# Attention layer: marking of absent edges moved one step earlier with a third mark buffer, and the row-sum pass writing its discarded output into spent memory

A Trainium2 kernel in raw Bass, reviewed for correctness before it was run.

## The reference

~~~python
import numpy as np
import jax
import jax.numpy as jnp
def _softmax(x, axis=-1):
    return jax.nn.softmax(x, axis=axis)
def _gelu(x):
    return jax.nn.gelu(x, approximate=True)
def _silu(x):
    return jax.nn.silu(x)
def _sigmoid(x):
    return jax.nn.sigmoid(x)
def _layernorm(x, axis=-1, eps=1e-5):
    m = jnp.mean(x, axis=axis, keepdims=True)
    v = jnp.var(x, axis=axis, keepdims=True)
    return (x - m) / jnp.sqrt(v + eps)
def _scatter_add(tgt, idx, src, axis=0):
    return tgt.at[idx].add(src)
def _segment_sum(src, seg, n):
    return jax.ops.segment_sum(src, seg, n)
kernel_name = 'mk_adj_resnorm_d2_adj_256_1b742d'
def setup_inputs(seed: int = 0):
    np.random.seed(seed)
    _w = jnp.asarray
    def _rec_inputs():
        import jax
        import jax.numpy as jnp
        _gk = jax.random.key(seed)
        x = -0.0005207 + 1.001 * jax.random.normal(jax.random.fold_in(_gk, 1), (8192, 256), jnp.float32)
        _a = jax.random.bernoulli(jax.random.fold_in(_gk, 2), 0.00390625, (8192, 8192))
        _af = _a.astype(jnp.float32)
        _af = _af * jax.random.uniform(jax.random.fold_in(_gk, 3), (8192, 8192), jnp.float32, 0.05, 0.999999)
        adj = _af
        return x, adj
    x, adj = _rec_inputs()
    def _L0_gnn_setup():
        import jax, jax.numpy as jnp
        import numpy as np
        N = 8192
        D = 256
        DENSITY = 0.02
        key = jax.random.key(seed)
        k1, k2, k3, k4 = jax.random.split(key, 4)
        inputs = jax.random.normal(k1, (N, D), dtype=jnp.float32)
        vals = jax.random.uniform(k2, (N, N), dtype=jnp.float32, minval=0.1, maxval=1.0)
        mask = jax.random.uniform(k3, (N, N), dtype=jnp.float32) < DENSITY
        adj = jnp.where(mask, vals, 0.0)
        H_v = 0.1 * jax.random.normal(k4, (D, 1), dtype=jnp.float32)
        return {'inputs': inputs, 'adj': adj, 'H_v': H_v}
    _L0_gnn_all = _L0_gnn_setup()
    _L0_gnn_in = {k: v for k, v in _L0_gnn_all.items() if k in ('H_v', )}
    del _L0_gnn_all
    def _L1_gnn_setup():
        import jax, jax.numpy as jnp
        import numpy as np
        N = 8192
        D_IN = 256
        D_OUT = 256
        key = jax.random.key(seed)
        k1, k2, k3 = jax.random.split(key, 3)
        x = jax.random.normal(k1, (N, D_IN), dtype=jnp.float32)
        adj = jax.random.uniform(k2, (N, N), dtype=jnp.float32)
        W = jax.random.normal(k3, (D_OUT, D_IN), dtype=jnp.float32) * (1.0 / np.sqrt(D_IN))
        return {'x': x, 'adj': adj, 'W': W}
    _L1_gnn_all = _L1_gnn_setup()
    _L1_gnn_in = {k: v for k, v in _L1_gnn_all.items() if k in ('W', )}
    del _L1_gnn_all
    return {
        "x": x,
        "adj": adj,
        "L0_gnn_H_v": _L0_gnn_in["H_v"],
        "L1_gnn_W": _L1_gnn_in["W"],
    }
def reference(x, adj, L0_gnn_H_v, L1_gnn_W):
    import jax
    import jax.numpy as jnp
    def _L0_gnn_ref(inputs, adj, H_v):
        import jax, jax.numpy as jnp
        import numpy as np
        N = 8192
        D = 256
        DENSITY = 0.02
        scores = jnp.squeeze(inputs @ H_v, -1)
        mask = adj != 0.0
        logits = adj * scores[None, :]
        neg = jnp.asarray(jnp.finfo(logits.dtype).min, logits.dtype)
        logits = jnp.where(mask, logits, neg)
        m = jnp.max(logits, axis=1, keepdims=True)
        e = jnp.where(mask, jnp.exp(logits - m), 0.0)
        s = jnp.sum(e, axis=1, keepdims=True)
        weights = e / jnp.where(s > 0, s, 1.0)
        return weights @ inputs
    def _L1_gnn_ref(x, adj, W):
        import jax, jax.numpy as jnp
        import numpy as np
        N = 8192
        D_IN = 256
        D_OUT = 256
        A_hat = adj + jnp.eye(adj.shape[0], dtype=adj.dtype)
        d_inv_sqrt = jnp.sum(A_hat, axis=1) ** (-0.5)
        A_norm = d_inv_sqrt[:, None] * A_hat * d_inv_sqrt[None, :]
        support = x @ W.T
        out = A_norm @ support
        return jax.nn.relu(out)
    x = _layernorm(x + _L0_gnn_ref(x, adj, L0_gnn_H_v), axis=-1)
    x = _layernorm(x + _L1_gnn_ref(x, adj, L1_gnn_W), axis=-1)
    return x
_drawn_inputs = setup_inputs
def setup_inputs(seed=0):
    import zlib
    import numpy as np
    out = dict(_drawn_inputs(seed))
    spreads = {}
    factors = {}
    for name, (base, spread) in spreads.items():
        noise = np.random.default_rng([zlib.crc32(name.encode()), seed]).standard_normal(out[name].shape)
        drawn = base * np.exp(spread * noise) if base else spread * noise
        out[name] = jnp.asarray(drawn.astype(out[name].dtype))
    for name, factor in factors.items():
        out[name] = (out[name] * factor).astype(out[name].dtype)
    return out
~~~

## The kernel before

This version passed the check below.

Parts that the change does not touch are left out, as marked.

~~~python
from contextlib import ExitStack
import math
import concourse.bass as bass
from concourse import mybir
ALU = mybir.AluOpType
ACT = mybir.ActivationFunctionType
F32 = mybir.dt.float32
F16 = mybir.dt.float16
BF16 = mybir.dt.bfloat16
I32 = mybir.dt.int32
AX_X = mybir.AxisListType.X
P = 128
N = 8192
D = 256
NB = N // P
GROUP = 1024
TILES = GROUP // P
STEPS = N // GROUP
LOAD = 2048
LOADS = N // LOAD
SLOTS = 3
RING = 4
QUARTERS = 4
QUARTER = NB // QUARTERS
EPS = 1e-5
MASKED = -(2.0 ** 100)
EXP_SHIFT = 15.0 * math.log(2.0)
EARLY = 2
X_TOP = 2.0 ** 14
ROW = D + 4
def value(r, off):
    return SLOTS * r + off
def ahead(off, t, k, steps):
    more, k = divmod(k + steps, STEPS)
    return off + more, does(t, more), k
def does(t, lag):
    return t is None or 0 <= t + lag < NB
def graph_network(nc, x, adj, h_v, w, out):
    scores_row = nc.dram_tensor("scores_row", (NB, P), F32).ap()
    y_rows = nc.dram_tensor("y_rows", (N, ROW), F32).ap()
    x1_rows = nc.dram_tensor("x1_rows", (N, ROW), F32).ap()
    with ExitStack() as ctx:
        ident = ctx.enter_context(nc.sbuf_tensor("ident", [P, P], F32))
        least_sum = ctx.enter_context(nc.sbuf_tensor("least_sum", [P, 1], F32))
        attention_layer(nc, x, adj, h_v, scores_row, y_rows, ident, least_sum)
        convolution_layer(nc, adj, w, y_rows, x1_rows, out, ident, least_sum)
def attention_layer(nc, x, adj, h_v, scores_row, y_rows, ident, least_sum):
    MARK_AHEAD, SCALE_AHEAD, MASK_AHEAD, EXP_AHEAD, PARTS_AHEAD, DMA_AHEAD, PE_AHEAD = \
        17, 16, 15, 6, 4, 3, 2
    HIGH_BY_DVE = [7]
    LOW_BY_DVE = [3, 7]
    with ExitStack() as ctx:
        def sb(name, shape, dt):
            return ctx.enter_context(nc.sbuf_tensor(name, shape, dt))
        def sem(name):
            return ctx.enter_context(nc.semaphore(name))
        x_parts = sb("x_parts", [P, NB, 2, D], F16)
        scores = sb("scores", [P, N], F32)
        logits = sb("logits", [P, SLOTS, N], F32)
        absent = sb("absent", [P, 2, GROUP], BF16)
        unused = sb("unused", [P, GROUP], BF16)
        high = sb("high", [P, 2, GROUP], F16)
        wT_hi = sb("wT_hi", [P, RING, GROUP], F16)
        wT_lo = sb("wT_lo", [P, RING, GROUP], F16)
        y = sb("y", [P, SLOTS, ROW], F32)
        step_max = sb("step_max", [P, SLOTS, STEPS], F32)
        step_exp_sum = sb("step_exp_sum", [P, SLOTS, STEPS], F32)
        step_adj_sum = sb("step_adj_sum", [P, SLOTS, STEPS], F32)
        row_max = sb("row_max", [P, SLOTS], F32)
        exp_bias = sb("exp_bias", [P, SLOTS], F32)
        present = sb("present", [P, SLOTS], F32)
        adj_sum = sb("adj_sum", [P, SLOTS], F32)
        exp_sum = sb("exp_sum", [P, SLOTS], F32)
        exp_inv = sb("exp_inv", [P, SLOTS], F32)
        factor = sb("factor", [P, SLOTS], F32)
        carrier = sb("carrier", [P, 2], F32)
        stats = sb("stats", [P, 6], F32)
        mean_var = sb("mean_var", [P, 2], F32)
        x_all = logits[:, 1:3, :].rearrange("p a (t d) -> p (a t) d", d=D)
        early = wT_lo[:, :, :].rearrange("p a j -> p (a j)").bitcast(F32)
        h_row = early[:, 0:D]
        score_cols = early[:, D:D + NB]
        score_rows = early[0:NB, 2 * D:2 * D + P]
        ones = early[0:1, 3 * D:3 * D + P]
        squares = sb("squares", [P, QUARTERS], F32)
        top = sb("top", [P, 1], F32)
        small = sb("small", [1, 8], F32)
        gains = sb("gains", [P, 2], F32)
        turned = [ctx.enter_context(nc.psum_tensor(f"turned{i}", [P, GROUP], F32)) for i in range(2)]
        acc = [ctx.enter_context(nc.psum_tensor(f"acc{i}", [P, 2 * D], F32)) for i in range(SLOTS)]
# ... lines 91 to 113 left out
        marked = sem("marked")
        adj_summed = sem("adj_summed")
        scaled = sem("scaled")
        masked = sem("masked")
        max_found = sem("max_found")
        bias_ready = sem("bias_ready")
        exp_done = sem("exp_done")
        high_by_act = sem("high_by_act")
        high_by_dve = sem("high_by_dve")
        low_by_pool = sem("low_by_pool")
        low_by_dve = sem("low_by_dve")
        dma_turned = [sem(f"dma_turned{i}") for i in range(RING)]
        carried = sem("carried")
        pe_turned = sem("pe_turned")
        hi_ready = sem("hi_ready")
        lo_ready = sem("lo_ready")
        multiplied = sem("multiplied")
        least_started = sem("least_started")
        tail = sem("tail")
        slots_free = sem("slots_free")
        y_ready = sem("y_ready")
        y_stored = sem("y_stored")
        y_free = sem("y_free")
        TAIL_STEPS = 7
        PAIRS = STEPS // 2
        HIGH_BY_ACT = [k for k in range(1, STEPS, 2) if k not in HIGH_BY_DVE]
        LOW_BY_POOL = [k for k in range(1, STEPS, 2) if k not in LOW_BY_DVE]
        def periods(eng, period):
            for t in (-3, -2, -1, 0):
                period(0, t, t)
            with eng.Fori(0, 20) as r:
                for off in (1, 2, 3):
                    period(r, off, None)
            for t in (61, 62, 63, 64):
                period(0, t, t)
        def static_below(r, g, n):
            return isinstance(r, int) and g < n
        def await_dma_turned(eng, r, off, k):
            eng.wait_ge(dma_turned[k % RING], 32 * (2 * value(r, off) + k // RING + 1))
        def low_place(off, k):
            return logits[:, off % SLOTS, k * GROUP:k * GROUP + GROUP // 2].bitcast(F16)
        def await_part(eng, by_dve, dve_steps, by_other, other_steps, r, off, k):
            ready, steps = (by_dve, dve_steps) if k in dve_steps else (by_other, other_steps)
            eng.wait_ge(ready, len(steps) * value(r, off) + steps.index(k) + 1)
        def make_high(eng, r, off, k):
            n = PAIRS * value(r, off) + k // 2
            if not static_below(r, n, 2):
                await_dma_turned(eng, r, off + (k - 4) // STEPS, (k - 4) % STEPS)
            eng.wait_ge(exp_done, STEPS * value(r, off) + k + 1)
            return (high[:, k // 2 % 2, :], logits[:, off % SLOTS, k * GROUP:(k + 1) * GROUP])
        def subtract_high(eng, r, off, k):
            await_part(eng, high_by_dve, HIGH_BY_DVE, high_by_act, HIGH_BY_ACT, r, off, k)
            return eng.tensor_tensor(low_place(off, k),
                                     logits[:, off % SLOTS, k * GROUP:(k + 1) * GROUP],
                                     high[:, k // 2 % 2, :], ALU.subtract)
        block = ctx.enter_context(nc.Block())
        @block.sync
        def _(sp):
            sp.sem_inc(y_free, SLOTS)
            def load(r, off, c):
                sp.dma_start(logits[:, off % SLOTS, c * LOAD:(c + 1) * LOAD],
                             adj[bass.ds(value(r, off) * P, P), c * LOAD:(c + 1) * LOAD]
                             ).then_inc(loaded[(off % SLOTS) * LOADS + c], 16)
            def prepare():
                sp.dma_start(h_row, h_v.rearrange("d a -> a d").to_broadcast((P, D))
                             ).then_inc(h_in, 16)
# ... lines 180 to 197 left out
            def store(r, off):
                sp.wait_ge(y_ready, value(r, off) + 1)
                sp.sem_inc(carried, 1)
                sp.dma_start(y_rows[bass.ds(value(r, off) * P, P), :],
                             y[:, off % SLOTS, :]).then_inc(y_stored, 16)
            def turn(r, off, k):
                await_part(sp, low_by_dve, LOW_BY_DVE, low_by_pool, LOW_BY_POOL, r, off, k)
                sp.sem_inc(carried, 1)
                g = STEPS * value(r, off) + k
                if not static_below(r, g, RING):
                    sp.wait_ge(multiplied, g - RING + 1)
                    sp.sem_inc(carried, 1)
                for to, of in ((wT_hi, high[:, k // 2 % 2, :]), (wT_lo, low_place(off, k))):
                    sp.dma_start_transpose(to[:, k % RING, :].rearrange("p (t i) -> p t i", i=P), of
                                           ).then_inc(dma_turned[k % RING], 16)
            def period(r, off, t):
                if t == -3:
                    prepare()
                for k in range(STEPS):
                    o, there, kk = ahead(off, t, k, DMA_AHEAD)
                    if there and kk % 2 == 1:
                        turn(r, o, kk)
                    if k == 1 and does(t, 0):
                        sp.wait_ge(y_free, value(r, off) + 1)
                        sp.sem_inc(carried, 1)
                        sp.dma_start(y[:, off % SLOTS, 0:D], x[bass.ds(value(r, off) * P, P), :]
                                     ).then_inc(x_loaded[off % SLOTS], 16)
                    if k % 2 == 0 and does(t, 0) and does(t, SLOTS):
                        sp.wait_ge(pe_turned, PAIRS * value(r, off) + k // 2 + 1)
                        sp.sem_inc(carried, 1)
                        await_dma_turned(sp, r, off, k + 1)
                        sp.sem_inc(carried, 1)
                        load(r, off + SLOTS, k // 2)
                    if k == 7 and does(t, -1):
                        store(r, off - 1)
                if does(t, -1):
                    sp.wait_ge(y_stored, 16 * value(r, off))
                    sp.sem_inc(y_free, 1)
            periods(sp, period)
        @block.gpsimd
        def _(pool):
            pool.memset(ident[:, :], 0.0).then_inc(ident_zero, 1)
            pool.wait_ge(ident_zero, 1)
            pool.affine_select(out=ident[:, :], in_=ident[:, :], compare_op=ALU.not_equal, fill=1.0,
                               base=0, pattern=[[-1, P]], channel_multiplier=1).then_inc(ident_ready, 1)
            def period(r, off, t):
                for k in range(STEPS):
                    o, there, _ = ahead(off, t, k, SCALE_AHEAD)
                    if there:
                        part = logits[:, o % SLOTS, k * GROUP:(k + 1) * GROUP]
                        if t == -2 and k % 2 == 0:
                            pool.wait_ge(scores_in[k // 2], 16)
                        pool.wait_ge(marked, STEPS * value(r, o) + k + 1)
                        pool.wait_ge(adj_summed, STEPS * value(r, o) + k + 1)
                        pool.tensor_tensor(part, part, scores[:, k * GROUP:(k + 1) * GROUP],
                                           ALU.mult).then_inc(scaled, 1)
                    o, there, kk = ahead(off, t, k, PARTS_AHEAD)
                    if there and kk in LOW_BY_POOL:
                        subtract_high(pool, r, o, kk).then_inc(low_by_pool, 1)
            periods(pool, period)
        @block.scalar
        def _(act):
            for q in range(QUARTERS):
                act.wait_ge(x_in[q], 16)
                rows = slice(q * QUARTER, (q + 1) * QUARTER)
                act.activation(x_parts[:, rows, 0, :], x_all[:, rows, :], ACT.Square,
                               accum_out=squares[:, q:q + 1]).then_inc(squared, 1)
            act.wait_ge(bound_ready, 1)
            act.activation(small[:, 2:3], small[:, 1:2], ACT.Sqrt).then_inc(rooted, 1)
            def x_high_part(q):
                rows = slice(q * QUARTER, (q + 1) * QUARTER)
                if q == 0:
                    act.wait_ge(gains_ready, 1)
                act.activation(x_parts[:, rows, 0, :], x_all[:, rows, :], ACT.Copy,
                               scale=gains[:, 0:1]).then_inc(x_high, 1)
            def sum_adj(r, off, k):
                u, g = off % SLOTS, STEPS * value(r, off) + k
                if k % 2 == 0:
                    act.wait_ge(loaded[u * LOADS + k // 2], 16 * (r + off // SLOTS + 1))
                if not static_below(r, g, 1):
                    act.wait_ge(adj_summed, g)
                act.activation(unused[:, :], logits[:, u, k * GROUP:(k + 1) * GROUP], ACT.Identity,
                               accum_out=step_adj_sum[:, u, k:k + 1]).then_inc(adj_summed, 1)
            def exponentiate(r, off, k):
                u = off % SLOTS
                part = logits[:, u, k * GROUP:(k + 1) * GROUP]
                if k == 0:
                    act.wait_ge(bias_ready, value(r, off) + 1)
                    act.wait_ge(slots_free, value(r, off) + 1)
                act.activation(part, part, ACT.Exp, bias=exp_bias[:, u:u + 1],
                               accum_out=step_exp_sum[:, u, k:k + 1]).then_inc(exp_done, 1)
            def high_from_psum(r, off, k):
                g = STEPS * value(r, off) + k
                act.wait_ge(pe_turned, PAIRS * value(r, off) + k // 2 + 1)
                if not static_below(r, g, RING):
                    act.wait_ge(multiplied, g - RING + 1)
                act.activation(wT_hi[:, k % RING, :], turned[k // 2 % 2][:, :],
                               ACT.Copy).then_inc(hi_ready, 1)
            def period(r, off, t):
                for k in range(STEPS):
                    o, there, kk = ahead(off, t, k, MARK_AHEAD)
                    if there:
                        sum_adj(r, o, kk)
                    if t == -2 and k % 2 == 1:
                        x_high_part(k // 2)
                    o, there, kk = ahead(off, t, k, PE_AHEAD)
                    if there and kk % 2 == 0:
                        high_from_psum(r, o, kk)
                    o, there, kk = ahead(off, t, k, PARTS_AHEAD)
                    if there and kk in HIGH_BY_ACT:
                        to, of = make_high(act, r, o, kk)
                        act.activation(to, of, ACT.Copy).then_inc(high_by_act, 1)
                    o, there, kk = ahead(off, t, k, EXP_AHEAD)
                    if there:
                        exponentiate(r, o, kk)
            periods(act, period)
        @block.vector
        def _(dve):
            dve.sem_inc(slots_free, SLOTS)
            dve.memset(least_sum[:, :], 3.0e38).then_inc(least_started, 1)
            dve.memset(ones, 1.0)
            links = [0]
            def then(ins):
                links[0] += 1
                ins.then_inc(chain, 1)
                dve.wait_ge(chain, links[0])
            dve.wait_ge(h_in, 16)
            for t in range(NB):
                if t % QUARTER == 0:
# ... lines 327 to 334 left out
            dve.wait_ge(scores_turn, 1)
            dve.tensor_copy(score_rows, scores_turned[0:NB, 0:P]).then_inc(score_rows_ready, 1)
            dve.wait_ge(top_turn, 1)
            then(dve.tensor_reduce(small[:, 0:1], top_turned[0:1, :], AX_X, ALU.max))
            dve.tensor_scalar(small[:, 1:2], small[:, 0:1], 2.0 ** -100, None, ALU.max
                              ).then_inc(bound_ready, 1)
            dve.wait_ge(rooted, 1)
            then(dve.tensor_scalar(small[:, 3:4].bitcast(I32), small[:, 2:3].bitcast(I32),
                                   0x7F800000, None, ALU.bitwise_and))
            then(dve.reciprocal(small[:, 4:5], small[:, 3:4]))
            dve.tensor_scalar(small[:, 7:8], small[:, 3:4], 1.0 / X_TOP, None, ALU.mult)
            dve.tensor_scalar(small[:, 6:7], small[:, 4:5], X_TOP, None, ALU.mult
                              ).then_inc(gain_pair, 1)
            dve.wait_ge(gain_spread, 1)
            dve.tensor_copy(gains[:, :], spread).then_inc(gains_ready, 1)
            dve.wait_ge(gains_ready, 1)
            def x_low_part(q):
                dve.wait_ge(x_high, q + 1)
                rows = slice(q * QUARTER, (q + 1) * QUARTER)
                dve.scalar_tensor_tensor(out=x_parts[:, rows, 1, :], in0=x_all[:, rows, :],
                                         scalar=gains[:, 0:1], in1=x_parts[:, rows, 0, :],
                                         op0=ALU.mult, op1=ALU.subtract).then_inc(x_low, 1)
            def mark(r, off, k):
                u, g = off % SLOTS, STEPS * value(r, off) + k
                if k % 2 == 0:
                    dve.wait_ge(loaded[u * LOADS + k // 2], 16 * (r + off // SLOTS + 1))
                if not static_below(r, g, 2):
                    dve.wait_ge(masked, g - 1)
                dve.tensor_scalar(absent[:, k % 2, :], logits[:, u, k * GROUP:(k + 1) * GROUP],
                                  0.0, MASKED, ALU.is_equal, ALU.mult).then_inc(marked, 1)
            def mask(r, off, k):
                u, g = off % SLOTS, STEPS * value(r, off) + k
                part = logits[:, u, k * GROUP:(k + 1) * GROUP]
                dve.wait_ge(marked, g + 1)
                dve.wait_ge(scaled, g + 1)
                dve.memset(carrier[:, k % 2:k % 2 + 1], 0.0)
                dve.tensor_tensor_reduce(part, part, absent[:, k % 2, :], 1.0, 2 * MASKED,
                                         ALU.add, ALU.max,
                                         step_max[:, u, k:k + 1]).then_inc(masked, 1)
            def finish_max(r, off):
                u, b = off % SLOTS, value(r, off)
                dve.wait_ge(masked, STEPS * b + STEPS)
                dve.tensor_reduce(row_max[:, u:u + 1], step_max[:, u, :], AX_X,
                                  ALU.max).then_inc(max_found, 1)
                dve.wait_ge(adj_summed, STEPS * b + STEPS)
                dve.tensor_reduce(adj_sum[:, u:u + 1], step_adj_sum[:, u, :], AX_X, ALU.add)
                dve.wait_ge(max_found, b + 1)
                dve.tensor_scalar(present[:, u:u + 1], row_max[:, u:u + 1], MASKED / 2,
                                  gains[:, 1:2], ALU.is_gt, ALU.mult)
                dve.tensor_scalar(exp_bias[:, u:u + 1], row_max[:, u:u + 1], -1.0, EXP_SHIFT,
                                  ALU.mult, ALU.add).then_inc(bias_ready, 1)
            def low_from_psum(r, off, k):
                dve.wait_ge(hi_ready, PAIRS * value(r, off) + k // 2 + 1)
                dve.tensor_tensor(wT_lo[:, k % RING, :], turned[k // 2 % 2][:, :],
                                  wT_hi[:, k % RING, :], ALU.subtract).then_inc(lo_ready, 1)
            def finish_block(r, off):
                u, b = off % SLOTS, value(r, off)
                def follows(ins, n):
                    ins.then_inc(tail, 1)
                    dve.wait_ge(tail, TAIL_STEPS * b + n)
                dve.wait_ge(exp_done, STEPS * b + STEPS)
                dve.wait_ge(bias_ready, b + 1)
                follows(dve.tensor_reduce(exp_sum[:, u:u + 1], step_exp_sum[:, u, :], AX_X,
# ... lines 398 to 415 left out
                dve.tensor_copy(y[:, u, D + 2:D + 3], mean_var[:, 0:1]).then_inc(y_ready, 1)
                dve.sem_inc(slots_free, 1)
            def period(r, off, t):
                for k in range(STEPS):
                    o, there, kk = ahead(off, t, k, MASK_AHEAD)
                    if there:
                        mask(r, o, kk)
                        if kk == STEPS - 1:
                            finish_max(r, o)
                    o, there, kk = ahead(off, t, k, MARK_AHEAD)
                    if there:
                        mark(r, o, kk)
                    if t == -2 and k % 2 == 1:
                        x_low_part(k // 2)
                    o, there, kk = ahead(off, t, k, PE_AHEAD)
                    if there and kk % 2 == 0:
                        low_from_psum(r, o, kk)
                    o, there, kk = ahead(off, t, k, PARTS_AHEAD)
                    if there and kk in HIGH_BY_DVE:
                        to, of = make_high(dve, r, o, kk)
                        dve.tensor_copy(to, of).then_inc(high_by_dve, 1)
                    if there and kk in LOW_BY_DVE:
                        subtract_high(dve, r, o, kk).then_inc(low_by_dve, 1)
                    if k == 4 and does(t, -1):
                        finish_block(r, off - 1)
            periods(dve, period)
        @block.tensor
        def _(pe):
# ... lines 444 to 452 left out
            def turn(r, off, k):
                m = PAIRS * value(r, off) + k // 2
                pe.wait_ge(exp_done, STEPS * value(r, off) + k + 1)
                if not static_below(r, m, 2):
                    pe.wait_ge(lo_ready, m - 1)
                for i in range(TILES):
                    at = k * GROUP + i * P
                    mm = pe.transpose(turned[k // 2 % 2][:, i * P:(i + 1) * P],
                                      logits[:, off % SLOTS, at:at + P], ident[:, :])
                mm.then_inc(pe_turned, 1)
            def period(r, off, t):
# ... lines 464 to 467 left out
                for k in range(STEPS):
                    o, there, kk = ahead(off, t, k, PE_AHEAD)
                    if there and kk % 2 == 0:
                        turn(r, o, kk)
                    if not does(t, 0):
                        continue
                    if k % 2 == 0:
# ... lines 475 to 477 left out
                    for i in range(TILES):
                        j = k * TILES + i
                        tile = slice(i * P, (i + 1) * P)
                        pe.matmul(acc[off % SLOTS][:, :], wT_hi[:, k % RING, tile],
                                  x_parts[:, j, :, :].rearrange("p a d -> p (a d)"),
                                  start=(j == 0), stop=(j == NB - 1), skip_group_check=True)
# ... lines 484 to 488 left out
def convolution_layer(nc, adj, w, y_rows, x1_rows, out, ident, least_sum):
    with ExitStack() as ctx:
        def sb(name, shape, dt):
            return ctx.enter_context(nc.sbuf_tensor(name, shape, dt))
# ... lines 493 to 497 left out
def prepare_support(nc, adj, w, y_rows, x1_rows, ident, least_sum, support, rows, step_top):
    BUFS = 4
    PAIR = 2
    PAIRS = NB // PAIR
    LOOPS = 5
    LAST = 3 + LOOPS * BUFS
    LATE = LOOPS * GROUP
    with ExitStack() as ctx:
        def sb(name, shape, dt):
            return ctx.enter_context(nc.sbuf_tensor(name, shape, dt))
        def sem(name):
            return ctx.enter_context(nc.semaphore(name))
# ... lines 510 to 523 left out
        w_turned = ctx.enter_context(nc.psum_tensor("w_turned", [P, 2 * D], F32))
        extremes_turned = ctx.enter_context(nc.psum_tensor("extremes_turned", [P, 512], F32))
        spread = extremes_turned[:, 2 * P:2 * P + 2]
        turned = [ctx.enter_context(nc.psum_tensor(f"x1_turned{i}", [P, PAIR * D], F32))
                  for i in range(2)]
        product = [ctx.enter_context(nc.psum_tensor(f"product{i}", [P, PAIR * D], F32))
# ... lines 530 to 565 left out
        def has(t, lag):
            return t is None or 0 <= t + lag < PAIRS
        def pair_of(dram, m):
            return dram[bass.ds(m * PAIR * P, PAIR * P), :].rearrange("(a p) d -> p a d", p=P)
        def await_x1_place(eng, r, off, t):
            if t is None or t + 2 >= BUFS:
# ... lines 572 to 574 left out
                eng.wait_ge(support_lo, done)
        def support_part(m, a, part):
            return support[:, bass.ds(m * PAIR + a, 1), part, :].rearrange("p a d -> p (a d)")
        block = ctx.enter_context(nc.Block())
        @block.sync
        def _(sp):
# ... lines 581 to 584 left out
            def period(r, off, t):
# ... lines 586 to 598 left out
                if t is None and off - 3 < EARLY:
                    i = off - 3
                    sp.dma_start(rows[:, i, bass.ds(r * GROUP, GROUP)],
                                 adj[i * P:(i + 1) * P, bass.ds(r * GROUP, GROUP)]
                                 ).then_inc(fetched[i], 16)
                if t in (LAST, LAST + 3):
# ... lines 605 to 611 left out
        def _(act):
# ... lines 613 to 615 left out
            def period(r, off, t):
# ... lines 617 to 638 left out
                if has(t, 2):
                    u = (off + 2) % BUFS
                    act.wait_ge(shift_ready, m + 3)
                    await_x1_place(act, r, off, t)
                    act.activation(x1[:, u, 1, 0:D], y[:, u, 1, 0:D], ACT.Identity,
                                   bias=shift[:, u:u + 1], scale=dinv[:, u, 1, 1:2]
                                   ).then_inc(x1_by_act, 1)
            periods(act, period, {0: root_of_bound})
        @block.vector
        def _(dve):
# ... lines 649 to 669 left out
            def find_gain():
# ... lines 671 to 674 left out
                follows(dve.tensor_scalar(small[:, 2:3], small[:, 2:3], float(D), 2.0 ** -100,
                                          ALU.mult, ALU.max))
                dve.sem_inc(bound_squared, 1)
                dve.wait_ge(bound_ready, 1)
                follows(dve.tensor_scalar(small[:, 4:5].bitcast(I32), small[:, 3:4].bitcast(I32),
# ... lines 680 to 694 left out
            def period(r, off, t):
# ... lines 696 to 728 left out
                if t is None and off - 5 in range(EARLY):
                    i = off - 5
                    dve.wait_ge(fetched[i], 16 * (r + 1))
                    dve.tensor_reduce(step_top[:, i, bass.ds(r, 1)],
                                      rows[:, i, bass.ds(r * GROUP, GROUP)],
                                      AX_X, ALU.max, apply_absolute_value=True)
                if t is not None and t >= LAST + 2 and t - (LAST + 2) < EARLY * (STEPS - LOOPS):
                    i, k = divmod(t - (LAST + 2), STEPS - LOOPS)
                    k += LOOPS
                    dve.wait_ge(fetched[i], 16 * (LOOPS + 1))
                    dve.tensor_reduce(step_top[:, i, k:k + 1],
                                      rows[:, i, k * GROUP:(k + 1) * GROUP],
                                      AX_X, ALU.max, apply_absolute_value=True)
            periods(dve, period, {0: find_gain})
# ... lines 743 to 787 left out
def aggregate(nc, adj, x1_rows, out, ident, support, rows, step_top):
    BY_PE = {2: 0, 4: 1, 7: 0}
    PE_ORDER = sorted(BY_PE)
    BY_DMA = [k for k in range(STEPS) if k not in BY_PE]
    PARTS_AHEAD, DMA_AHEAD, PE_AHEAD = 4, 3, 2
    with ExitStack() as ctx:
        def sb(name, shape, dt):
            return ctx.enter_context(nc.sbuf_tensor(name, shape, dt))
        def sem(name):
            return ctx.enter_context(nc.semaphore(name))
        parts = sb("parts", [P, RING, 2, GROUP], F16)
        aT = sb("aT", [P, RING, 2, GROUP], F16)
        ident16 = sb("ident16", [P, P], F16)
        top = sb("row_top", [P, SLOTS, 3], F32)
# ... lines 802 to 816 left out
        turned = [ctx.enter_context(nc.psum_tensor(f"a_turned{i}", [P, 2 * GROUP], F16)) for i in range(2)]
        acc = [ctx.enter_context(nc.psum_tensor(f"a_acc{i}", [P, 2 * D], F32)) for i in range(SLOTS)]
# ... lines 819 to 835 left out
        slots_free = sem("a_slots_free")
        carried = sem("carried")
        stored = sem("stored")
        result_free = sem("result_free")
        TAIL_STEPS = 6
        SCALING_STEPS = 4
# ... lines 842 to 858 left out
        def _(sp):
            sp.sem_inc(result_free, SLOTS)
            def load(r, off, c):
                sp.dma_start(rows[:, off % SLOTS, c * LOAD:(c + 1) * LOAD],
                             adj[bass.ds(value(r, off) * P, P), c * LOAD:(c + 1) * LOAD]
                             ).then_inc(loaded[(off % SLOTS) * LOADS + c], 16)
            def turn(r, off, k):
                g = STEPS * value(r, off) + k
                sp.wait_ge(lo_ready, g + 1)
                sp.sem_inc(carried, 1)
                if not (isinstance(r, int) and g < RING):
                    sp.wait_ge(multiplied, g - RING + 1)
                    sp.sem_inc(carried, 1)
                sp.dma_start_transpose(
                    aT[:, k % RING, :, :].rearrange("p a (t i) -> p (a t) i", i=P),
                    parts[:, k % RING, :, :].rearrange("p a j -> p (a j)")
                ).then_inc(dma_turned[k % RING], 16)
            def period(r, off, t):
# ... lines 877 to 880 left out
                for k in range(STEPS):
                    o, there, kk = ahead(off, t, k, DMA_AHEAD)
                    if there and kk in BY_DMA:
                        turn(r, o, kk)
# ... lines 885 to 895 left out
                if does(t, -1):
                    sp.wait_ge(stored, 16 * value(r, off))
                    sp.sem_inc(result_free, 1)
            periods(sp, period)
        @block.scalar
        def _(act):
            def high_part(r, off, k):
                g = STEPS * value(r, off) + k
                u = off % SLOTS
                act.wait_ge(scale_ready, value(r, off) + 1)
                if not (isinstance(r, int) and g < RING):
                    transposed_by(act, r, off + (k - RING) // STEPS, (k - RING) % STEPS)
                act.activation(parts[:, k % RING, 0, :], rows[:, u, k * GROUP:(k + 1) * GROUP],
                               ACT.Copy, scale=scale[:, u:u + 1]).then_inc(hi_ready, 1)
            def evacuate(r, off, k):
                m = len(BY_PE) * value(r, off) + PE_ORDER.index(k)
                g = STEPS * value(r, off) + k
                act.wait_ge(pe_turned, m + 1)
                if not (isinstance(r, int) and g < RING):
                    act.wait_ge(multiplied, g - RING + 1)
                act.activation(aT[:, k % RING, :, :].rearrange("p a j -> p (a j)"),
                               turned[BY_PE[k]][:, :], ACT.Copy).then_inc(evacuated, 1)
            def period(r, off, t):
                for k in range(STEPS):
                    o, there, kk = ahead(off, t, k, PARTS_AHEAD)
                    if there:
                        high_part(r, o, kk)
                    o, there, kk = ahead(off, t, k, PE_AHEAD)
                    if there and kk in BY_PE:
                        evacuate(r, o, kk)
# ... lines 926 to 937 left out
        def _(dve):
            dve.sem_inc(slots_free, SLOTS)
            dve.tensor_copy(ident16[:, :], ident[:, :]).then_inc(ident16_ready, 1)
            dve.memset(eps[:, :], EPS)
            def find_top(r, off, k):
                u = off % SLOTS
                if k % 2 == 0:
                    dve.wait_ge(loaded[u * LOADS + k // 2],
                                16 * (r + off // SLOTS + (0 if u < EARLY else 1)))
                dve.tensor_reduce(step_top[:, u, k:k + 1], rows[:, u, k * GROUP:(k + 1) * GROUP],
                                  AX_X, ALU.max, apply_absolute_value=True).then_inc(topped, 1)
            def find_scale(r, off):
                u, b = off % SLOTS, value(r, off)
                def follows(ins, n):
                    ins.then_inc(scaling, 1)
                    dve.wait_ge(scaling, SCALING_STEPS * b + n)
                if not (isinstance(r, int) and b < EARLY):
                    dve.wait_ge(topped, STEPS * (b - EARLY + 1))
                follows(dve.tensor_reduce(top[:, u, 0:1], step_top[:, u, :], AX_X, ALU.max), 1)
# ... lines 957 to 964 left out
            def low_part(r, off, k):
# ... lines 966 to 968 left out
                dve.scalar_tensor_tensor(out=parts[:, k % RING, 1, :],
                                         in0=rows[:, u, k * GROUP:(k + 1) * GROUP],
                                         scalar=scale[:, u:u + 1], in1=parts[:, k % RING, 0, :],
                                         op0=ALU.mult, op1=ALU.subtract).then_inc(lo_ready, 1)
# ... lines 973 to 996 left out
            def normalise(r, off):
# ... lines 998 to 1002 left out
                dve.tensor_scalar(result[:, u, :], y[:, :], mean_var[:, 0:1], rstd[:, 0:1],
                                  ALU.subtract, ALU.mult).then_inc(tail, 1)
                dve.sem_inc(slots_free, 1)
            def period(r, off, t):
                if t == -1:
                    find_scale(0, 0)
                for k in range(STEPS):
                    o, there, kk = ahead(off, t, k, PARTS_AHEAD)
                    if there:
                        low_part(r, o, kk)
# ... lines 1013 to 1025 left out
        def _(pe):
            pe.wait_ge(ident16_ready, 1)
            def turn(r, off, k):
# ... lines 1029 to 1031 left out
                pe.wait_ge(lo_ready, STEPS * value(r, off) + k + 1)
                if not (isinstance(r, int) and m < since):
                    pe.wait_ge(evacuated, m - since + 1)
                for i in range(2 * TILES):
# ... lines 1036 to 1044 left out
            def period(r, off, t):
                if does(t, 0):
                    pe.wait_ge(slots_free, value(r, off) + 1)
                for k in range(STEPS):
                    o, there, kk = ahead(off, t, k, PE_AHEAD)
                    if there and kk in BY_PE:
                        turn(r, o, kk)
                    if not does(t, 0):
                        continue
                    turned_by(r, off, k)
# ... lines 1055 to 1065 left out
def kernel(**inputs):
# ... lines 1067 to 1071 left out
    for name in ("x", "adj", "L0_gnn_H_v", "L1_gnn_W"):
        a = np.ascontiguousarray(inputs[name])
        arrays[f"in_{name}"] = a
        args.append(nc.dram_tensor(f"in_{name}", a.shape, mybir.dt.from_np(a.dtype),
                                   kind="ExternalInput").ap())
    out = nc.dram_tensor("out_0", (N, D), F32, kind="ExternalOutput").ap()
    graph_network(nc, *args, out)
    r = run_bass_kernel_spmd(nc, [arrays], core_ids=[0])
    return r.results[0]["out_0"]
~~~

## The change

The change gives the masking pipeline more slack by running `mark` 18 steps ahead and the adjacency sum 17 steps ahead, where both ran at 17 before. That needs three mark buffers instead of two. SBUF use stays flat because the separate `unused` tensor is dropped: the discarded elementwise output of the sum now goes into the upper half of an odd logits chunk whose fp16 parts are already made, or into a `wT_hi` slot before the pipeline fills. The reload of that logits chunk additionally waits for the sum that used it.

~~~diff
--- before.py
+++ after.py
@@ -44,10 +44,11 @@
         least_sum = ctx.enter_context(nc.sbuf_tensor("least_sum", [P, 1], F32))
         attention_layer(nc, x, adj, h_v, scores_row, y_rows, ident, least_sum)
         convolution_layer(nc, adj, w, y_rows, x1_rows, out, ident, least_sum)
 def attention_layer(nc, x, adj, h_v, scores_row, y_rows, ident, least_sum):
-    MARK_AHEAD, SCALE_AHEAD, MASK_AHEAD, EXP_AHEAD, PARTS_AHEAD, DMA_AHEAD, PE_AHEAD = \
-        17, 16, 15, 6, 4, 3, 2
+    MARK_AHEAD, SUM_AHEAD, SCALE_AHEAD, MASK_AHEAD = 18, 17, 16, 15
+    EXP_AHEAD, PARTS_AHEAD, DMA_AHEAD, PE_AHEAD = 6, 4, 3, 2
+    MARKS = 3
     HIGH_BY_DVE = [7]
     LOW_BY_DVE = [3, 7]
     with ExitStack() as ctx:
         def sb(name, shape, dt):
@@ -56,10 +57,9 @@
             return ctx.enter_context(nc.semaphore(name))
         x_parts = sb("x_parts", [P, NB, 2, D], F16)
         scores = sb("scores", [P, N], F32)
         logits = sb("logits", [P, SLOTS, N], F32)
-        absent = sb("absent", [P, 2, GROUP], BF16)
-        unused = sb("unused", [P, GROUP], BF16)
+        absent = sb("absent", [P, MARKS, GROUP], BF16)
         high = sb("high", [P, 2, GROUP], F16)
         wT_hi = sb("wT_hi", [P, RING, GROUP], F16)
         wT_lo = sb("wT_lo", [P, RING, GROUP], F16)
         y = sb("y", [P, SLOTS, ROW], F32)
@@ -149,8 +149,10 @@
         def static_below(r, g, n):
             return isinstance(r, int) and g < n
         def await_dma_turned(eng, r, off, k):
             eng.wait_ge(dma_turned[k % RING], 32 * (2 * value(r, off) + k // RING + 1))
+        def mark_place(off, k):
+            return (off * STEPS + k) % MARKS
         def low_place(off, k):
             return logits[:, off % SLOTS, k * GROUP:k * GROUP + GROUP // 2].bitcast(F16)
         def await_part(eng, by_dve, dve_steps, by_other, other_steps, r, off, k):
             ready, steps = (by_dve, dve_steps) if k in dve_steps else (by_other, other_steps)
@@ -226,8 +228,10 @@
                         sp.wait_ge(pe_turned, PAIRS * value(r, off) + k // 2 + 1)
                         sp.sem_inc(carried, 1)
                         await_dma_turned(sp, r, off, k + 1)
                         sp.sem_inc(carried, 1)
+                        sp.wait_ge(adj_summed, STEPS * value(r, off) + k + SUM_AHEAD + 1)
+                        sp.sem_inc(carried, 1)
                         load(r, off + SLOTS, k // 2)
                     if k == 7 and does(t, -1):
                         store(r, off - 1)
                 if does(t, -1):
@@ -269,15 +273,21 @@
                 if q == 0:
                     act.wait_ge(gains_ready, 1)
                 act.activation(x_parts[:, rows, 0, :], x_all[:, rows, :], ACT.Copy,
                                scale=gains[:, 0:1]).then_inc(x_high, 1)
-            def sum_adj(r, off, k):
+            def unused_place(r, off, t, k):
+                o, there, kk = ahead(off, t, k, 2 - (k + 1) % 2)
+                if not there:
+                    return wT_hi[:, RING - 1, :].bitcast(BF16)
+                await_part(act, low_by_dve, LOW_BY_DVE, low_by_pool, LOW_BY_POOL, r, o, kk)
+                return logits[:, o % SLOTS, kk * GROUP + GROUP // 2:(kk + 1) * GROUP].bitcast(BF16)
+            def sum_adj(r, off, k, unused):
                 u, g = off % SLOTS, STEPS * value(r, off) + k
                 if k % 2 == 0:
                     act.wait_ge(loaded[u * LOADS + k // 2], 16 * (r + off // SLOTS + 1))
                 if not static_below(r, g, 1):
                     act.wait_ge(adj_summed, g)
-                act.activation(unused[:, :], logits[:, u, k * GROUP:(k + 1) * GROUP], ACT.Identity,
+                act.activation(unused, logits[:, u, k * GROUP:(k + 1) * GROUP], ACT.Identity,
                                accum_out=step_adj_sum[:, u, k:k + 1]).then_inc(adj_summed, 1)
             def exponentiate(r, off, k):
                 u = off % SLOTS
                 part = logits[:, u, k * GROUP:(k + 1) * GROUP]
@@ -294,11 +304,11 @@
                 act.activation(wT_hi[:, k % RING, :], turned[k // 2 % 2][:, :],
                                ACT.Copy).then_inc(hi_ready, 1)
             def period(r, off, t):
                 for k in range(STEPS):
-                    o, there, kk = ahead(off, t, k, MARK_AHEAD)
+                    o, there, kk = ahead(off, t, k, SUM_AHEAD)
                     if there:
-                        sum_adj(r, o, kk)
+                        sum_adj(r, o, kk, unused_place(r, off, t, k))
                     if t == -2 and k % 2 == 1:
                         x_high_part(k // 2)
                     o, there, kk = ahead(off, t, k, PE_AHEAD)
                     if there and kk % 2 == 0:
@@ -357,19 +367,19 @@
             def mark(r, off, k):
                 u, g = off % SLOTS, STEPS * value(r, off) + k
                 if k % 2 == 0:
                     dve.wait_ge(loaded[u * LOADS + k // 2], 16 * (r + off // SLOTS + 1))
-                if not static_below(r, g, 2):
-                    dve.wait_ge(masked, g - 1)
-                dve.tensor_scalar(absent[:, k % 2, :], logits[:, u, k * GROUP:(k + 1) * GROUP],
+                if not static_below(r, g, MARKS):
+                    dve.wait_ge(masked, g - MARKS + 1)
+                dve.tensor_scalar(absent[:, mark_place(off, k), :], logits[:, u, k * GROUP:(k + 1) * GROUP],
                                   0.0, MASKED, ALU.is_equal, ALU.mult).then_inc(marked, 1)
             def mask(r, off, k):
                 u, g = off % SLOTS, STEPS * value(r, off) + k
                 part = logits[:, u, k * GROUP:(k + 1) * GROUP]
                 dve.wait_ge(marked, g + 1)
                 dve.wait_ge(scaled, g + 1)
                 dve.memset(carrier[:, k % 2:k % 2 + 1], 0.0)
-                dve.tensor_tensor_reduce(part, part, absent[:, k % 2, :], 1.0, 2 * MASKED,
+                dve.tensor_tensor_reduce(part, part, absent[:, mark_place(off, k), :], 1.0, 2 * MASKED,
                                          ALU.add, ALU.max,
                                          step_max[:, u, k:k + 1]).then_inc(masked, 1)
             def finish_max(r, off):
                 u, b = off % SLOTS, value(r, off)
~~~

## The check

The check is the build for the chip, then a run in the instruction-level simulator with its race detector on. The run must end, and the outputs must be finite and agree with the reference within bounds. The ways it can end:

A. it passes
B. a data race: two accesses to the same memory (SBUF, PSUM or DRAM) that nothing orders, a PSUM bank conflict among them
C. a semaphore race: a wait that different increments can meet, or an increment or clear that is not ordered with a wait and can change what the wait sees
D. deadlock or hang: instructions wait on each other for ever, whether the build finds the cycle, the simulator stops, or the run times out
E. NaN or inf turns up in an output or on the way
F. wrong values: finite, but they differ from the reference by more than the check allows
G. a read of memory that was never written or still holds another tile's data, or an access out of bounds
H. the build refuses the kernel: no space, an operand or instruction that the hardware rules do not allow, or a check of the builder such as low-precision accumulation
I. the chip stops the program with an error

## The review, before the run

Riskiest first: the discarded output in `logits`.

**Place and size.** `unused_place` takes `2 - (k + 1) % 2` steps ahead. For k = 0..7 this gives chunks 1, 3, 3, 5, 5, 7, 7 and chunk 1 of the next block. The chunk is always odd, so `pe.transpose` never reads it. The slice is 512 fp32, or 1024 bf16, which matches the input. The low part occupies the first 512 words, so the transpose DMA still reading `low_place` touches other bytes.

**Earlier readers.** `subtract_high` reads the whole chunk, and `await_part(act, low_by_dve, ...)` waits for exactly that instruction. `subtract_high` itself waits for the high copy, and that copy waits for the exp. All earlier accesses are therefore ordered.

**Sum input against output.** At k = 0..6 the sum reads slot off+2 and writes slot off. At k = 7 it reads off+3, which is slot off, and writes off+1. They never overlap. Two sums that share a place are ordered by `act.wait_ge(adj_summed, g)`.

**Reload.** The pair (k, k+1) is reloaded at even k. Chunk k+1 was last scribbled on by ACT at step k, in the sum with g = 8b+k+17. The new wait `STEPS * value(r, off) + k + SUM_AHEAD + 1` is 8b+k+18, exactly that sum's completion. The last load is at b = 60, k = 6 and needs 504 of 512 increments. For t = -3..-1 and t ≥ 61 no load is issued here.

**Startup place.** While `there` is false, sums with g = 0..15 write `wT_hi[:, RING - 1, :]`. Only odd steps 3 and 7 use that slot, through DMA.
- The first such DMA, `turn(0, 3)`, waits for `low_by_dve`, which follows `high_by_act` for step 3.
- ACT issues that copy at t = -1, k = 7. The sum just before it waited for `adj_summed` ≥ 16, so all sixteen scribbles have finished.
- The visible early scratch lies in `wT_lo`, not `wT_hi`.

**Mark ring.** `mark_place` equals g % 3, because 3r blocks contribute 24r. It therefore agrees between `mark` and `mask` even when r and off split a block differently. Mark g waits for `masked` ≥ g-2, so mask g-3 is done. That mask is issued just before the mark in the same DVE step (18-15 = 3). `static_below(r, g, MARKS)` skips only g = 0, 1, 2.

**Deadlock.**
- ACT step k now needs a low part issued at pool or DVE step k-3 (even k) or k-2 (odd k). Those steps need sums only from ACT step k-3 or earlier.
- SP step k needs ACT step k. ACT step k needs SP results at least three steps old for transposes and seven for loads.
- DVE at k = 6 marks block off+3 chunk 0, whose load SP issues at step 0 of the same period.
- At t = -1, k = 7, ACT waits for `low_by_pool` ≥ 1, issued by pool at k = 5 after ACT's high part at k = 5.
- At t = -2, mark(1, 0) moves from k = 7 to k = 6. Three `x_low_part` calls precede it in both versions, so the dependency on x staging is unchanged.

**Semaphores.** `adj_summed` is raised only by ACT, and each low semaphore by one engine. The extra SP wait has its `carried` increment, like its neighbours.

**Space and types.** `absent` takes 6 KiB per partition; the old pair plus `unused` also took 6 KiB. The bitcasts follow forms already in use, F32 to a 16-bit type and a same-width view.

**Numerics and reads.** The values summed, marked, scaled and masked are unchanged. Pool still waits for both `marked` and `adj_summed` before scaling in place. Nothing reads the scribbled bytes before a load replaces them.

**Least trust:** the reload of an odd chunk against the ACT scribble, plus the omitted preparation lines, which could still name `unused` or use `wT_hi`. The first closes exactly on the count. For the second, ACT has already waited for `bound_ready` before its first sum, which would order earlier DVE scratch there.

A 87%, B 5%, C 1%, D 3%, E 0.5%, F 1%, G 0.5%, H 1.5%, I 0.5%.

Forecast: A.

## The result

The version failed with a data race.

~~~text
RaceCondition: Single-core race (core 0)
WRITE(carrier) without proper synchronization with prior op WRITE(carrier) which is DVE instruction #3601, but this WRITE is only synchronized with DVE instructions through #3600.
Prior Instruction I-2473 : DVE Memset wait:S[scaled]>=510 out=[dt.float32@carrier_set+1:[[2, 128], [1, 1]]] mode=Const constant=0 
Current Instruction I-2485 : DVE Memset wait:S[scaled]>=512 out=[dt.float32@carrier_set+1:[[2, 128], [1, 1]]] mode=Const constant=0 
~~~

## The repair

A later version passed the same check. Against the failing version:

~~~diff
--- before.py
+++ after.py
@@ -67,19 +67,19 @@
         step_exp_sum = sb("step_exp_sum", [P, SLOTS, STEPS], F32)
         step_adj_sum = sb("step_adj_sum", [P, SLOTS, STEPS], F32)
         row_max = sb("row_max", [P, SLOTS], F32)
         exp_bias = sb("exp_bias", [P, SLOTS], F32)
         present = sb("present", [P, SLOTS], F32)
         adj_sum = sb("adj_sum", [P, SLOTS], F32)
         exp_sum = sb("exp_sum", [P, SLOTS], F32)
         exp_inv = sb("exp_inv", [P, SLOTS], F32)
         factor = sb("factor", [P, SLOTS], F32)
-        carrier = sb("carrier", [P, 2], F32)
+        carrier = sb("carrier", [P, STEPS], F32)
         stats = sb("stats", [P, 6], F32)
         mean_var = sb("mean_var", [P, 2], F32)
         x_all = logits[:, 1:3, :].rearrange("p a (t d) -> p (a t) d", d=D)
         early = wT_lo[:, :, :].rearrange("p a j -> p (a j)").bitcast(F32)
         h_row = early[:, 0:D]
         score_cols = early[:, D:D + NB]
         score_rows = early[0:NB, 2 * D:2 * D + P]
         ones = early[0:1, 3 * D:3 * D + P]
         squares = sb("squares", [P, QUARTERS], F32)
@@ -371,19 +371,19 @@
                 if not static_below(r, g, MARKS):
                     dve.wait_ge(masked, g - MARKS + 1)
                 dve.tensor_scalar(absent[:, mark_place(off, k), :], logits[:, u, k * GROUP:(k + 1) * GROUP],
                                   0.0, MASKED, ALU.is_equal, ALU.mult).then_inc(marked, 1)
             def mask(r, off, k):
                 u, g = off % SLOTS, STEPS * value(r, off) + k
                 part = logits[:, u, k * GROUP:(k + 1) * GROUP]
                 dve.wait_ge(marked, g + 1)
                 dve.wait_ge(scaled, g + 1)
-                dve.memset(carrier[:, k % 2:k % 2 + 1], 0.0)
+                dve.memset(carrier[:, k:k + 1], 0.0)
                 dve.tensor_tensor_reduce(part, part, absent[:, mark_place(off, k), :], 1.0, 2 * MASKED,
                                          ALU.add, ALU.max,
                                          step_max[:, u, k:k + 1]).then_inc(masked, 1)
             def finish_max(r, off):
                 u, b = off % SLOTS, value(r, off)
                 dve.wait_ge(masked, STEPS * b + STEPS)
                 dve.tensor_reduce(row_max[:, u:u + 1], step_max[:, u, :], AX_X,
                                   ALU.max).then_inc(max_found, 1)
                 dve.wait_ge(adj_summed, STEPS * b + STEPS)
~~~

## Which parts matter

Each of these was run through the same check:

- only the part of the repair at lines 76 to 76 (from `carrier = sb("carrier", [P, 2], F32)`) of the failing version: failed with a data race, as before
- only the part of the repair at lines 380 to 380 (from `dve.memset(carrier[:, k % 2:k % 2 + 1], 0.0)`) of the failing version: was refused by the build ("IndexError: slice (Some(2), Some(3), None) for dimension 1 is out of range [0, 2] for [128, 2] /   line 451, in _: periods(dve, period) /   line 143, in periods: period(0, t, t)")

## Why

The fault is in `mask`, in a line that the change did not edit: `dve.memset(carrier[:, k % 2:k % 2 + 1], 0.0)`. This memset has no `then_inc`, and it reuses its column every second step. Write g for `STEPS * value(r, off) + k`. Memset g and memset g-2 hit the same column, so something must make DVE wait, before memset g, for memset g-2 or for a later DVE instruction.

Two waits that recur at every step while marks are issued could do that. One is `dve.wait_ge(marked, g + 1)` in `mask` itself, which covers the DVE instructions up to mark g; `dve.wait_ge(scaled, g + 1)` rests on the same mark through Pool. With the old distance of 2, mark g came after mask g-2, so this wait covered memset g-2. With the distance of 3, mark g comes after mask g-3 but before mask g-2, so it no longer does. The other is in `mark`, which runs after `mask` in the same DVE step and waits on `masked`. The `tensor_tensor_reduce` that raises `masked` comes after its own memset on the same engine, so that wait covers the memset too.

While marks are still being issued, the `masked` wait gives the same cover in both versions. Let s = 8t + k; step s issues mask s+15.
- Before: mark s+17 waits for `masked` ≥ s+16.
- After: mark s+18 waits for `masked` ≥ (s+18)-3+1 = s+16.

In both, mask s+15 is finished before the next step. The difference is where the marks run out, since there are 512 of them.
- Before: mark 511 was at s = 494 (t = 61, k = 6) and waited for `masked` ≥ 510, so mask 509 was done. Memset 510 collides with 508 and memset 511 with 509. Both were covered.
- After: mark 511 is at s = 493 (t = 61, k = 5) and waits for `masked` ≥ 509, so only mask 508 is done. Mask 509 follows at s = 494, mask 510 at 495 and mask 511 at 496, with no mark between them.

Memset 511 writes column 1, as memset 509 did, and nothing has waited for mask 509. The wait in `finish_max` for all 512 comes after memset 511.

The tool's message fits this count. The prior memset waits on `scaled` ≥ 510, which is g = 509, and the current one on ≥ 512, which is g = 511. DVE is "only synchronized with DVE instructions through #3600" because `mask` for g = 511 waits for `marked` ≥ 512, which is mark 511. Memset 509 is the next DVE instruction after that mark, which agrees with #3601.

The repair widens `carrier` to `[P, STEPS]` and indexes it with `k`. Reuse is then eight steps apart: memsets 509, 510 and 511 use columns 5, 6 and 7, last written by 501, 502 and 503, all inside the cover of mask 508. The overlapping pair is gone, so this is a cure and not a silencing. No wait was added; `mask`'s own wait for mark g, which is issued after mask g-3, now covers memset g-8.

The runs of parts decide which lines count. The index line removes the overlap. The wider tensor alone still races, because the index is still `k % 2`. The index line alone is refused with an IndexError, because the tensor is too narrow. The width is therefore only room for the index.

The moved discard output, the three mark buffers and the extra reload wait all stay in the version that passed, so none of them had to be undone.

Four columns indexed with `k % 4` should also suffice, as 511 would then meet 507; so should a wait for `masked` ≥ g-1 in front of the memset. Neither was run.

## On a chip

No harm is shown: both memsets write 0.0 into the same column, and no printed line reads `carrier`, so either order leaves the same bytes. This rests on the printed code; no chip run is shown, and some lines are left out.

## The review in hindsight

The forecast was A and gave B only 5%. The review never mentions `carrier`, although its memset stands as an unchanged line in the diff, directly above the edited `tensor_tensor_reduce`.

The step that stopped short is the mark ring: "Mark g waits for `masked` ≥ g-2, so mask g-3 is done. That mask is issued just before the mark in the same DVE step (18-15 = 3)." The arithmetic is right, but it was used only for `absent`. The review does not ask what else this order protects, or whether it lasts as long as the masks do.

The start of the ring was examined ("`static_below(r, g, MARKS)` skips only g = 0, 1, 2"); the end was not. Two things in the code would have shown the fault. The memset carries no `then_inc` and repeats its column every two steps, so it must borrow its order from elsewhere. And with `MARK_AHEAD` minus `MASK_AHEAD` raised from 2 to 3, the last three masks follow the last mark, while `k % 2` allows only two.

The points closed about the discard output, the mark ring and the reload stand: the repaired version keeps those lines and passed.

## What to carry to other kernels

When a change moves a pipeline stage or deepens its ring, list every buffer on that engine that borrows its order from the stage's waits or from waits on the stage's semaphore, including dummy writes in lines the change does not edit. Then count the drain as carefully as the fill: after the stage's last trip its waits stop, while the later stages go on for as many trips as the distance between them. For a scratch place reused every n trips without a wait of its own, compare n with that distance and name the wait that orders each reuse; here the distance went from 2 to 3 with n = 2. The race detector reports two unordered writes on one engine even when both write the same constant.
